# A change to a kernel

A Trainium2 kernel in raw Bass. Each change is traced through the code before it is run; then its result is given, and at the end why.

## The kernel

This version passes the check below. Parts that the changes do not touch are left out, as marked.

~~~python
import concourse.bass as bass
from concourse import mybir
from contextlib import ExitStack
def attention_layers(nc, x, ctx_nat, ctx_tr, self_mask, ctx_mask, front, dec, out):
    f32, f32r, i32 = mybir.dt.float32, mybir.dt.float32r, mybir.dt.int32
    ALU, ACT, AX = mybir.AluOpType, mybir.ActivationFunctionType, mybir.AxisListType
    ds = bass.ds
    B, S, E = x.shape
    _, S2, C = ctx_nat.shape
    L, _, HDIM = dec["sa_q"].shape
    P = 128
    EK = E // P
    D = 64
    H = HDIM // D
    HC = HDIM // P
    FC = dec["ff_w1"].shape[2] // P
    NB = 2
    PAIRS = B // NB
    T2 = NB * S
    KJ = 3
    KR = S2 // KJ
    G = 4
    GB = H // G
    SG = NB * GB
    NH = NB * H
    V2 = HDIM // 512
    S2E = S2 + S2 % 2
    FRONT_SCALE = float(E) ** -0.5
    SCALE = float(D) ** -0.5
    MASKED = -1.0e9 / SCALE
# ... lines 31 to 41 stand in the diff
    QC = {"proj0": V2, "proj1": 1 + V2, "tr0": 0, "tr1": 0}
    QC_SETS = (("proj0", "proj1"), ("tr0", "tr1"))
    QC_FILLS = HALF // 2
    Q_END = 1 + V2 + QC_FILLS + HC
    CV_FILLS = HALF // 2
    CA_OUT = Q_END + CV_FILLS
    FF_OUT = CA_OUT + 1 + FC // 2
    PROBS = 6
    ROWS = H * S
    TB = ROWS // P
    NT = NB * TB
# ... lines 53 to 62 left out
    DUOS = SG // 2
    KEY_STEPS = {t: c for c, t in enumerate((1, 2, 3, 4, 6, 7, 9, 10))}
    QUERY_STEPS = {t: c for c, t in enumerate((14, 16, 17, 19, 21, 23, NT, NT + 2))}
# ... lines 66 to 73 stand in the diff
    SUM_BANKS = ("sum0", "sum1", "tr0", "tr1")
    BEFORE_SUMS = {"sum0": 1 + HALF, "sum1": 1 + HALF, "tr0": QC_FILLS, "tr1": QC_FILLS}
    MAIN = {"proj0": V2 + QC_FILLS + HC + CV_FILLS + 1 + FC // 2 + 1, "proj1": FF_OUT + 1, "score0": (SG + NT) // 2,
# ... lines 77 to 87 stand in the diff
            self.part, self.it, self.n = part, it, {}
            self.self_0 = NT if part == 2 else 0
            self.tr_0 = QC_FILLS + HALVES if part == 2 else 0
        def base(self, name):
            if self.part == FRONT_LOOP:
                return 0
            if self.part == START:
                return FRONT[name]
            return FRONT[name] + BETWEEN.get(name, 0) + self.it * MAIN[name]
        def at(self, name, k):
            return self.base(name) + k
        def emptied(self, name, k):
            return self.base(name) + k + 1
        def next(self, name):
            self.n[name] = self.n.get(name, 0) + 1
            return self.n[name] - 1
        def check(self):
            want = (FRONT, BETWEEN, MAIN)[self.part]
            for name, n in self.n.items():
                assert n == want[name], (name, n, want[name])
# ... lines 108 to 110 left out
    with scope:
        def sb(name, shape, dt=f32):
            return scope.enter_context(nc.sbuf_tensor(name, shape, dt))
        def in_one_place(name, name_r, shape, dt=f32, dt_r=f32r):
            with nc.sbuf_tensor(name, shape, dt) as first:
                pass
            return first, sb(name_r, shape, dt_r)
        def sem(name):
            return scope.enter_context(nc.semaphore(name))
        ident = sb("ident", [P, P])
        eps = sb("eps", [S, 2, NB])
        minus_half = sb("minus_half", [S, NB])
        t_all = sb("t_all", [S, B, E])
        ctxT = sb("ctxT", [P, B * S2])
# ... lines 125 to 136 stand in the diff
        pre = sb("pre", [P, 2, EK])
        o_bias = sb("o_bias", [S, 3, E])
        tw = sb("tw", [S, NB, E])
        stats = sb("stats", [S, NB, 6])
        mv2 = sb("mv", [S, NU, NB, 2])
        mv = mv2[:, 0]
# ... lines 143 to 152 stand in the diff
        qcaT = oT
        qcT, qc_high = in_one_place("qcT", "qc_high", [P, NB, ROWS])
        before_low, qc_low = in_one_place("before_low", "qc_low", [P, NB, ROWS])
# ... lines 156 to 159 left out
        qT = before_low[:, 0, :].rearrange("p (c t) -> p c t", c=HC)
        prob = sb("prob", [P, PROBS, G * S])
        pT = sb("pT", [P, 2, HT, S2B])
# ... lines 163 to 170 stand in the diff
        smask = sb("smask", [S, NB, S], i32)
        sbias = sb("sbias", [S, NB, S])
        cmask, cbias = in_one_place("cmask", "cbias", [P, NB, S2], i32, f32)
# ... lines 174 to 179 left out
        fw = [q_flat[:, 0:FW], q_flat[:, FW:2 * FW], oT[:, :, :].rearrange("p c t -> p (c t)")[:, 0:FW]]
        fwq = [a[:, 0:EK * E].rearrange("p (k n) -> p k n", k=EK) for a in fw]
# ... lines 182 to 189 stand in the diff
        k_end, q_end = NB * EK * S2, NB * EK * S2 + EK * T2
        def by_chunk(a):
# ... lines 192 to 210 left out
        banks = {n: scope.enter_context(nc.psum_tensor(n, [P, 512], f32))
                 for n in ("proj0", "proj1", "score0", "score1", "tr0", "tr1", "sum0", "sum1")}
        ready = {n: sem(f"{n}_ready") for n in banks}
        taken = {n: sem(f"{n}_taken") for n in banks if "score" not in n}
        setup_ids = sem("setup_ids")
        setup_done = sem("setup_done")
        front_loaded = [sem(f"front_loaded{n}") for n in range(3)]
        rows_loaded = sem("rows_loaded")
        x_loaded = sem("x_loaded")
        fmask_loaded = sem("fmask_loaded")
        ctx_loaded = sem("ctx_loaded")
        smask_loaded = sem("smask_loaded")
        cmask_loaded = sem("cmask_loaded")
        smask_used = sem("smask_used")
# ... lines 225 to 231 stand in the diff
        stats_ready = sem("stats_ready")
        rstd_ready = sem("rstd_ready")
        tn_ready = sem("tn_ready")
        resid_ready = sem("resid_ready")
        negmax_ready = sem("negmax_ready")
        exp_ready = sem("exp_ready")
        rtotal_ready = sem("rtotal_ready")
        prob_ready = sem("prob_ready")
        turned = sem("turned")
        pool_passed = sem("pool_passed")
        split_ready = sem("split_ready")
        high_ready = sem("high_ready")
# ... lines 244 to 250 stand in the diff
        CTX_DMAS = GROUPS * (NB + 1)
        ROW_DMAS = 7
        block = scope.enter_context(nc.Block())
        @block.sync
        def _(sp):
# ... lines 256 to 259 left out
            def load_pair_ctx4(p):
                whole = KB - 1
                for g in range(GROUPS):
                    for b in range(NB):
                        sp.dma_start(ctx4[g * R:(g + 1) * R, b, 0:whole, :],
                                     ctx_nat[ds(p * NB + b, 1), 0:whole * R].rearrange("o (j k) c -> k (o j) c", k=R))\
                            .then_inc(ctx_loaded, 16)
                    sp.dma_start(ctx4[g * R:g * R + KEYS[whole], :, whole, :],
                                 ctx_nat[ds(p * NB, NB), whole * R:S2].rearrange("b k c -> k b c")).then_inc(ctx_loaded, 16)
# ... lines 269 to 272 left out
                sp.dma_start(smask[:, :, :], self_mask[ds(p * NB, NB)].rearrange("b q k -> q b k")).then_inc(smask_loaded, 16)
            def load_pair_cmask(p):
# ... lines 275 to 299 stand in the diff
                for n, name in enumerate(("pre_g", "pre_b")):
                    sp.dma_start(pre[:, n, :], dec[name][ds(l, 1)].rearrange("o p k -> p (o k)"))\
                        .then_inc(loaded["small"], 16)
                sp.dma_start(o_bias[:, 2, :], dec["ff_b2"][ds(l, 1)].partition_broadcast(S)).then_inc(loaded["small"], 16)
            def load_out_bias(n, name, l):
                sp.dma_start(o_bias[:, n, :], dec[name][ds(l, 1)].partition_broadcast(S)).then_inc(loaded[name], 16)
# ... lines 306 to 326 left out
            for n, name in enumerate(("norm_g", "norm_b")):
                sp.dma_start(norm[:, n, :], dec[name]).then_inc(rows_loaded, 16)
# ... lines 329 to 350 stand in the diff
                next_layer, layer_after = (min((it + n) // PAIRS, L - 1) for n in (1, 2))
                next_p = (p + 1) % PAIRS
                new_layer = p == PAIRS - 1 and l < L - 1
                if new_layer:
                    sp.wait_ge(resid_ready, at.at("resid", 1))
                    load_out_bias(0, "sa_ob", l + 1)
# ... lines 357 to 388 stand in the diff
        @block.gpsimd
        def _(pool):
# ... lines 391 to 396 left out
            pool.memset(kT[:, 0, :], 0.0).then_inc(setup_ids, 1)
# ... lines 398 to 404 left out
            def inverse_std(at, which, u=0):
                k = at.next("stats")
                pool.wait_ge(stats_ready, at.at("stats", k + 1))
                pool.tensor_tensor(veps[:, u], mv2[:, u, :, 1], eps[:, which, :], ALU.add).then_inc(pool_step, 1)
                pool.wait_ge(pool_step, at.at("pool", at.next("pool") + 1))
                pool.tensor_tensor(rstd2[:, u], veps[:, u], minus_half[:, :], ALU.pow).then_inc(rstd_ready, 1)
            def add_bias(bias, tw=tw):
# ... lines 412 to 422 stand in the diff
                name = FRONT_TR[u % 2]
# ... lines 424 to 474 stand in the diff
                    for i in range(NT):
                        row = prob[:, i % PROBS, 0:S2]
# ... lines 477 to 486 stand in the diff
                    pool.wait_ge(tn_ready, at.at("tn", 2 * NB))
                    pool.wait_ge(loaded["small"], (l + 1) * (16 * SMALL))
                    add_bias(o_bias[:, 2, :])
                    for g in range(4, 7):
# ... lines 491 to 500 stand in the diff
            def fill(at, name):
                if name in taken:
                    pe.wait_ge(taken[name], at.emptied(name, at.next(name)))
                return banks[name]
            def done(ins, name):
                ins.then_inc(ready[name], 1)
# ... lines 507 to 538 left out
            for n in range(3):
# ... lines 540 to 560 left out
                def front_scores(u):
                    for b in range(NB):
# ... lines 563 to 566 left out
                        if k >= NB:
                            if (k - NB) // (NU * NB) == 1:
                                pe.wait_ge(exp_ready, at.at("exp", k - NB + 1))
# ... lines 570 to 590 left out
                if n != 1:
                    for u in range(NU):
                        for b in range(NB):
                            name = f"tr{b}"
                            pe.wait_ge(prob_ready, at.at("prob", (n * NU + u) * NB + b + 1))
# ... lines 596 to 604 left out
                for u in range(NU):
                    for b in range(NB):
                        if n != 1:
                            pe.wait_ge(taken[f"tr{b}"], at.emptied(f"tr{b}", before.get(f"tr{b}", 0) + u + 1))
                        else:
                            pe.wait_ge(prob_ready, at.at("prob", (n * NU + u) * NB + b + 1))
# ... lines 611 to 627 left out
                if n != 1:
                    for u in range(NU):
                        pe.wait_ge(taken["proj0"], at.emptied("proj0", before["proj0"] + u + 1))
                        out_rows(at, [faT[u][:, e, :] for e in range(EK)], [fwo[n][:, e, :] for e in range(EK)])
            at.check()
            pe.wait_ge(front_done, PAIRS)
            def normed(at, n, name, a=tn):
                pe.wait_ge(tn_ready, at.at("tn", NB * (n + 1)))
                transposes_of(at, a, name)
            def projected(at, name, w, m, c):
                project(at, name, [w[:, k, c * P:(c + 1) * P] for k in range(EK)], [m[:, k, :] for k in range(EK)])
            def projected_in_parts(at, name, w, high, low, c):
# ... lines 640 to 656 stand in the diff
            def emptied(at, *names):
                for name in names:
                    pe.wait_ge(taken[name], at.emptied(name, at.n[name]))
            def values(at, banks_of_values, tokens=(tnT_next_high, tnT_next_high, tnT_next_low),
                       weights_of=[w_vq_parts[:, n, :, :] for n in (0, 1, 0)]):
                for i in banks_of_values:
                    b, n = i // V2, i % V2
                    col = n * 512
                    project(at, f"proj{n % 2}", [a[:, k, b * S:(b + 1) * S] for a in tokens for k in range(EK)],
                            [w[:, k, col:col + 512] for w in weights_of for k in range(EK)])
            OUT_SLOTS = ("sum1", "proj1")
            def self_scores(at, duo):
                b, c = heads_of(duo)
                pe.wait_ge(negmax_ready, at.at("negmax", at.self_0 + 2 * duo))
                for n in range(G):
                    for h in range(2):
                        rows = slice(h * D, (h + 1) * D)
                        ins = pe.matmul(banks[f"score{h}"][0:S, n * S:(n + 1) * S], qT[rows, c + n, b * S:(b + 1) * S],
                                        kT[rows, c + n, b * S:(b + 1) * S], start=True, stop=True)
                        if n == G - 1:
                            done(ins, f"score{h}")
            def self_transposes(at, g):
                k = at.self_0 + g
                pe.wait_ge(prob_ready, at.at("prob", k + 1))
# ... lines 681 to 685 left out
            def self_sums(at, duo):
# ... lines 687 to 695 left out
                done(ins, f"sum{duo % 2}")
# ... lines 697 to 703 stand in the diff
            emptied(at, "proj0", "proj1")
            self_scores(at, 0)
            chunked(at, w_vq[:, 1, :, :], tnT_next, range(G, HC))
# ... lines 707 to 709 left out
            pe.wait_ge(loaded["first_w_v"], 16)
# ... lines 711 to 727 left out
            for l in range(L):
                for p in range(PAIRS):
                    it = l * PAIRS + p
                    next_layer = min(l + (p + 1) // PAIRS, L - 1)
                    at = Place(MAIN_LOOP, it)
                    def weights(name):
# ... lines 734 to 762 stand in the diff
                                pe.wait_ge(taken[f"sum{h}"], at.emptied(f"sum{h}", (SUM_Q + c) // 2 + 1))
                            names = QC_SETS[c // 2 % 2]
                            upper, lower = (fill(at, name) for name in names)
# ... lines 766 to 773 left out
                    pe.wait_ge(ctx_loaded, 16 * PAIRS + (it + 1) * (16 * CTX_DMAS))
                    pe.wait_ge(split_ready, it + 1)
                    for t in range(END):
                        if t < NT:
# ... lines 778 to 787 left out
                            high, low = (a[:, b, tile] for a in (qc_high, qc_low))
                            project(at, f"score{t % 2}", [high, high, low], [ctx_parts[:, n, b, :] for n in (0, 1, 0)])
                        if t in KEY_STEPS:
                            c = KEY_STEPS[t]
                            if c == 0:
                                pe.wait_ge(loaded["w_k"], (next_layer + 1) * 16)
# ... lines 794 to 801 stand in the diff
                            if piece == 0:
                                pe.wait_ge(turned, at.at("turned", HT * (m + 1)))
                                sum_banks = [fill(at, name) for name in SUM_BANKS]
# ... lines 805 to 812 left out
                        if t == SCORE_0:
                            for i in range(2):
                                pe.wait_ge(taken[f"proj{i}"], at.emptied(f"proj{i}", at.n[f"proj{i}"] - 1 + i))
# ... lines 816 to 838 left out
                    self_sums(at, 0)
# ... lines 840 to 854 stand in the diff
                            self_transposes(at, g)
                            if g == 5:
                                normed(at, 2, "proj0", tn_next)
# ... lines 858 to 863 left out
        def _(act):
            def filled(at, name):
                act.wait_ge(ready[name], at.at(name, at.next(name) + 1))
# ... lines 867 to 878 left out
            for n in range(3):
                def front_query(u):
                    bank = filled(at, "proj0")
                    plus(fqT[u][:, 0, :], bank[:, 0:T2], fcol[:, n, 0, 0:1]).then_inc(taken["proj0"], 1)
                def front_keys(u):
                    for b in range(NB):
                        bank = filled(at, "proj0")
                        plus(fkT[u][:, b, 0, :], bank[:, 0:S2], fcol[:, n, 1, 0:1]).then_inc(taken["proj0"], 1)
# ... lines 887 to 901 left out
                for u in range(NU):
                    name = FRONT_TR[u % 2]
                    bank = filled(at, name)
                    copy(ftnT[u][:, :, :].rearrange("p k t -> p (k t)"), bank[:, 0:EK * T2]).then_inc(taken[name], 1)
# ... lines 906 to 918 left out
                for u in range(NU):
                    bank = filled(at, "sum0")
                    copy(fcT[u][:, 0:S], bank[:, 0:S]).then_inc(taken["sum0"], 1)
                if n != 1:
# ... lines 923 to 929 stand in the diff
                                         scale=scale_bias[:, 0, k:k + 1], bias=scale_bias[:, 1, k:k + 1])
                    if to_parts:
                        ins.then_inc(tn_full_ready, 1)
                if to_parts:
                    act.wait_ge(tn_full_ready, EK * at.at("tn_high", at.next("tn_high") + 1))
                    act.sem_inc(taken[name], 1)
                else:
                    ins.then_inc(taken[name], 1)
# ... lines 938 to 948 left out
            def chunk(at, o, n, func=ACT.Copy, **kw):
                bank = filled(at, "proj0")
                act.activation(o, bank[0:o.shape[0], 0:n], func, **kw).then_inc(taken["proj0"], 1)
            def values(at, b):
                chunk(at, v[:, b, 0:512], 512)
# ... lines 954 to 960 left out
            def attended(at, duo):
                b, c = heads_of(duo)
                bank = filled(at, "sum0")
                copy(oT[:, c:c + G, b * S:(b + 1) * S], bank[:, 0:G * S].rearrange("p (n s) -> p n s", n=G))\
# ... lines 965 to 971 stand in the diff
                for c in range(half, half + G, 2):
# ... lines 973 to 982 left out
            self_exponentials(at, 5)
# ... lines 984 to 990 stand in the diff
            at.check()
            for l in range(L):
                for p in range(PAIRS):
# ... lines 994 to 1000 stand in the diff
                        first = c // 2 * G + c % 2
                        copy(heads(qc_high, first), banks[name][:, 0:2 * T2].rearrange("p (n b s) -> p n b s", n=2, b=NB))\
                            .then_inc(high_ready, 1)
                    for n in range(0, HC + 2, 2):
                        if n < HC:
                            bank = filled(at, "sum0")
                            copy(qcaT[:, n, :], bank[:, 0:T2]).then_inc(taken["sum0"], 1)
# ... lines 1008 to 1031 left out
                    chunk(at, oT[:, 4:6, :].rearrange("p c t -> p (c t)"), 2 * T2)
                    self_exponentials(at, 2)
                    self_exponentials(at, 3)
# ... lines 1035 to 1041 stand in the diff
                            self_exponentials(at, 4, range(c, c + 2))
                        chunk(at, hT[:, c, :], T2, ACT.Relu, bias=f_b1[:, c:c + 1])
                        if c < FC // 2:
                            self_exponentials(at, 5, range(c, c + 2))
                        else:
# ... lines 1047 to 1053 stand in the diff
        @block.vector
        def _(dve):
            def filled(at, name):
                dve.wait_ge(ready[name], at.at(name, at.next(name) + 1))
# ... lines 1058 to 1077 left out
            def wait_rstd(at):
                dve.wait_ge(rstd_ready, at.at("stats", at.next("stats") + 1))
# ... lines 1080 to 1084 left out
            for n in range(3):
                def front_query(u):
                    bank = filled(at, "proj1")
                    plus(fqT[u][:, 1, :], bank[:, 0:T2], fcol[:, n, 0, 1:2]).then_inc(taken["proj1"], 1)
# ... lines 1089 to 1151 left out
                    dve.tensor_copy(fcT[u][:, S:T2], bank[:, 0:S]).then_inc(taken["sum1"], 1)
# ... lines 1153 to 1178 left out
            def normed(at, a, o=tn):
                wait_rstd(at)
                for b in range(NB):
                    normalise(o[:, b, :], a, b).then_inc(tn_ready, 1)
            def parts_of_normed(at, full, high, low):
                done = at.at("tn_high", at.next("tn_high") + 1)
                for k in range(EK):
                    dve.wait_ge(tn_full_ready, EK * (done - 1) + k + 1)
                    ins = dve.tensor_copy(high[:, k, :], full[:, k, :])
                ins.then_inc(tn_high_ready, 1)
                gate(tn_high_ready, done)
                dve.tensor_tensor(low[:, :, :], full[:, :, :], high[:, :, :].bitcast(f32), ALU.subtract).then_inc(tn_low_ready, 1)
            def chunk(at, o, n):
                bank = filled(at, "proj1")
                dve.tensor_copy(o, bank[0:o.shape[0], 0:n]).then_inc(taken["proj1"], 1)
            def values(at, b):
                chunk(at, v[:, b, 512:1024], 512)
# ... lines 1196 to 1200 left out
            def self_reciprocals(at, g):
                cols = slice(G * g, G * g + G)
# ... lines 1203 to 1224 left out
            def attended(at, duo):
                b, c = heads_of(duo)
                bank = filled(at, "sum1")
                dve.tensor_copy(oT[:, c:c + G, b * S:(b + 1) * S], bank[:, 0:G * S].rearrange("p (n s) -> p n s", n=G))\
                    .then_inc(taken["sum1"], 1)
# ... lines 1230 to 1271 left out
            for l in range(L):
                for p in range(PAIRS):
                    it = l * PAIRS + p
                    at = Place(MAIN_LOOP, it)
                    next_tokens = t_all[:, ds((p + 2) % PAIRS * NB, NB), :]
                    def residual(o, with_statistics=True, between=None):
                        dve.wait_ge(resid_ready, at.at("resid", at.next("resid") + 1))
# ... lines 1279 to 1288 left out
                    dve.wait_ge(cmask_loaded, (it + 1) * 16)
                    dve.tensor_scalar(cbias[:, :, :], cmask[:, :, :], 0.0, MASKED, ALU.is_equal, ALU.mult)\
                        .then_inc(cbias_written, 1)
                    gate(cbias_written, it + 1)
# ... lines 1293 to 1299 stand in the diff
                        name = QC_SETS[c // 2 % 2][c % 2]
                        first = c // 2 * G + c % 2
                        dve.wait_ge(high_ready, at.at("high", c + 1))
                        dve.tensor_tensor(heads(qc_low, first), banks[name][:, 0:2 * T2].rearrange("p (n b s) -> p n b s", n=2, b=NB),
                                          heads(qc_high, first).bitcast(f32), ALU.subtract).then_inc(taken[name], 1)
                    for n in range(1, HC + 3, 2):
                        if n < HC:
                            bank = filled(at, "sum1")
                            dve.tensor_copy(qcaT[:, n, :], bank[:, 0:T2]).then_inc(taken["sum1"], 1)
# ... lines 1309 to 1318 left out
                    for t in range(NT + TURN_LAG):
# ... lines 1320 to 1329 left out
                        if 0 <= t - 1 < NT:
                            col = G * SG + t - 1
                            dve.wait_ge(exp_ready, at.at("exp", t))
                            dve.reciprocal(rtotal[:, col:col + 1], total[:, col:col + 1]).then_inc(rtotal_ready, 1)
                        if 0 <= t - TURN_LAG < NT:
# ... lines 1335 to 1339 left out
                            dve.wait_ge(prob_ready, at.at("prob", i + 1))
                            dve.transpose(pT[:, m % 2, i % HT, :], prob[:, i % PROBS, 0:S2B]).then_inc(turned, 1)
# ... lines 1342 to 1359 left out
                    residual(tw, between=lambda: self_reciprocals(at, 3))
# ... lines 1361 to 1367 stand in the diff
                        bank = filled(at, "proj1")
                        dve.tensor_scalar(hT[:, c, :], bank[:, 0:T2], f_b1[:, c:c + 1], 0.0, ALU.add, ALU.max)\
# ... lines 1370 to 1390 left out
_DECODER = ["sa_kv", "sa_q", "sa_ow", "sa_ob", "ca_kv", "ca_q", "ca_ow", "ca_ob", "ff_w1", "ff_b1", "ff_w2", "ff_b2",
            "pre_g", "pre_b", "norm_g", "norm_b"]
_COLUMNS = ("bq", "bk", "bv", "ff_b1", "pre_g", "pre_b", "norm_g", "norm_b")
_FRONT = [["Wq", "bq", "Wk", "bk", "Wv", "bv", "Wo", "bo"], ["Wq", "bq", "Wk", "bk", "Wv", "bv", "gamma", "beta"],
          ["Wq", "bq", "Wk", "bk", "Wv", "bv", "Wo", "bo"]]
def kernel(**inputs):
# ... lines 1397 to 1402 left out
    def give(name, a):
        a = _np.ascontiguousarray(a)
        arrays[name] = a
        return nc.dram_tensor(name, a.shape, _mybir.dt.from_np(a.dtype), kind="ExternalInput").ap()
# ... lines 1407 to 1413 left out
    dec = {n: give(n, (columns if n in _COLUMNS else _np.asarray)(inputs["L3_xattn_" + n])) for n in _DECODER}
# ... lines 1415 to 1423 left out
~~~

## The check

Each version is built for the chip and then run in the instruction-level simulator with its race detector on. The run must end, and the outputs must be finite and agree with the reference within bounds. A version can fail by a data race, a semaphore race, a deadlock, NaN or inf, wrong values, a read of memory that it has not written, or a refusal by the build. The simulator fills memory that was never written with NaN and refuses most reads of bytes that still belong to an earlier tile.

## Change 1, to the kernel above

~~~diff
--- before.py
+++ after.py
@@ -31,11 +31,12 @@
     NU = PAIRS
     assert B == NU * NB and NU % 2 == 0
     FRONT_TR = ("proj0", "sum0")
+    IN_PARTS = [(l, name) for l in range(L) for name in ("sa_q", "sa_v")]
+    ROUNDS_OF_PARTS = EK * len(IN_PARTS)
+    PARTS_BEFORE_NORM = EK * 8
     FRONT = {"proj0": 14 * NU - 3 * NU // 2, "proj1": 14 * NU, "score0": 3 * NU, "score1": 3 * NU, "tr0": 2 * NU,
              "tr1": 2 * NU, "sum0": 3 * NU + 3 * NU // 2, "sum1": 3 * NU, "stats": NU, "tn": NU, "resid": 2 * NU, "negmax": 3 * NB * NU,
-             "exp": 3 * NB * NU, "prob": 3 * NB * NU, "rtotal": 0, "turned": 0, "dve": (4 * NB + 3) * NU, "pool": NU, "high": 0, "tn_high": 0, "tn_low": 0}
-    CUT = 256
-    CUTS = EK * HDIM // CUT
+             "exp": 3 * NB * NU, "prob": 3 * NB * NU, "rtotal": 0, "turned": 0, "dve": (4 * NB + 3) * NU, "pool": NU + ROUNDS_OF_PARTS, "high": 0, "tn_high": 0}
     SELF_MASKED = -1.0e30
     HALF = HC // 2
     SA_OUT = 0
@@ -66,8 +67,6 @@
     SUM_STEPS = {HT * m + t: (m, i) for m in range(HALVES - 1) for i, t in enumerate((11, 13, 15))}
     SUM_STEPS.update({NT + 4 + i: (HALVES - 1, i) for i in range(PIECES)})
     TAKE_STEPS = {HT * m + 16: m for m in range(HALVES - 2)}
-    Q_CUT_STEPS = range(1, 1 + CUTS)
-    F_CUT_STEPS = range(12, 12 + CUTS)
     SCORE_0 = NT + 1
     END = NT + 4 + PIECES
     SUM_Q = 2
@@ -77,11 +76,10 @@
             "score1": (SG + NT) // 2, "tr0": QC_FILLS + HALVES + SG // 2, "tr1": QC_FILLS + HALVES + SG // 2,
             "sum0": 1 + HALF + HALVES + DUOS // 2, "sum1": 1 + HALF + HALVES + 1 + DUOS // 2 + 1,
             "stats": 3, "tn": 3 * NB, "resid": 3, "negmax": SG + NT, "exp": SG + NT,
-            "prob": SG + NT, "rtotal": SG + NT, "turned": NT, "dve": 3, "pool": 4 + 4 * CUTS, "high": HC,
-            "tn_high": 3, "tn_low": 3}
+            "prob": SG + NT, "rtotal": SG + NT, "turned": NT, "dve": 3, "pool": 4, "high": HC, "tn_high": 1}
     BETWEEN = {"proj0": 2 + V2 + HC, "proj1": V2 + HC, "score0": SG // 2, "score1": SG // 2, "tr0": SG // 2, "tr1": SG // 2,
                "sum0": DUOS // 2, "sum1": DUOS // 2, "stats": 2, "tn": 2 * NB, "negmax": SG, "exp": SG, "prob": SG,
-               "rtotal": SG, "dve": 2, "pool": 2 + CUTS // 2, "tn_high": 1, "tn_low": 1}
+               "rtotal": SG, "dve": 2, "pool": 2, "tn_high": 1}
     FRONT_LOOP, START, MAIN_LOOP = range(3)
     class Place:
         def __init__(self, part, it=0):
@@ -125,12 +123,13 @@
         ctx4 = sb("ctx4", [P, NB, KB, C])
         ctx_parts = sb("ctx_parts", [P, 2, NB, S2E], f32r)
         w_vq, w_vq_parts = in_one_place("w_vq", "w_vq_parts", [P, 2, EK, HDIM])
-        w_cf, w_cf_parts = in_one_place("w_cf", "w_cf_parts", [P, 2, EK, HDIM])
         w_k = sb("w_k", [P, EK, HDIM])
         w_o = sb("w_o", [P, HC, E])
+        c_q = sb("c_q", [P, EK, HDIM])
         c_kT = sb("c_kT", [P, HC, C])
         c_v = sb("c_v", [P, HDIM])
         c_o = sb("c_o", [P, HC, E])
+        f_1 = sb("f_1", [P, EK, FC * P])
         f_2 = sb("f_2", [P, FC, E])
         f_b1 = sb("f_b1", [P, FC])
         norm = sb("norm", [P, 2, EK])
@@ -143,10 +142,10 @@
         veps = sb("veps", [S, NU, NB])
         rstd2 = sb("rstd", [S, NU, NB])
         rstd = rstd2[:, 0]
-        tnT, tnT_high = in_one_place("tnT", "tnT_high", [P, EK, T2])
+        tnT = sb("tnT", [P, EK, T2])
         tnT_next, tnT_next_high = in_one_place("tnT_next", "tnT_next_high", [P, EK, T2])
         tnT_next_low = sb("tnT_next_low", [P, EK, T2], f32r)
-        kT, kT_parts = in_one_place("kT", "kT_parts", [P, HC, T2])
+        kT = sb("kT", [P, HC, T2])
         v_all = sb("v", [P, NB * HDIM])
         v = v_all[0:S, :].rearrange("p (b n) -> p b n", b=NB)
         oT = sb("oT", [P, HC, T2])
@@ -163,8 +162,8 @@
         probT = pT[0:KR, 0, :, :].rearrange("p t k -> p (t k)")[:, 0:2 * KJ * G * S]\
             .rearrange("p (n j s) -> p n j s", n=2, j=KJ)
         tnT_next_full = pT[:, 1, HT - 2:HT, :].rearrange("p t k -> p (t k)")[:, 0:EK * T2].rearrange("p (k t) -> p k t", k=EK)
-        tnT_full_1, tnT_low_1 = kT[:, 0:EK, :], kT_parts[:, 0:EK, :]
-        tnT_full_2, tnT_low_2 = (a[:, 1, 0:EK * T2].rearrange("p (k t) -> p k t", k=EK) for a in (before_low, qc_low))
+        stored_parts = {key: nc.dram_tensor(f"{key[1]}_parts_{key[0]}", [P, 2, EK, HDIM], f32, kind="Internal").ap()
+                        for key in IN_PARTS}
         negmax = sb("negmax", [P, G * SG + NT])
         total = sb("total", [P, G * SG + NT])
         rtotal = sb("rtotal", [P, G * SG + NT])
@@ -182,8 +181,8 @@
         fwo = [a[:, EK * E:2 * EK * E].rearrange("p (k n) -> p k n", k=EK) for a in fw]
         fwk = [a[:, 2 * EK * E:2 * EK * E + E] for a in fw]
         fwv = [a[:, 2 * EK * E + E:FW] for a in fw]
-        f2_flat, co_flat, wo_flat, kT_flat = (a[:, :, :].rearrange("p k n -> p (k n)") for a in (f_2, c_o, w_o, kT))
-        f1_flat, cq_flat = (w_cf[:, n, :, :].rearrange("p k n -> p (k n)") for n in range(2))
+        f1_flat, f2_flat, co_flat, cq_flat, wo_flat, kT_flat = (
+            a[:, :, :].rearrange("p k n -> p (k n)") for a in (f_1, f_2, c_o, c_q, w_o, kT))
         low_0, low_1 = before_low[:, 0, :], before_low[:, 1, :]
         pT_rest = pT[:, 1, :, :].rearrange("p t k -> p (t k)")
         prob_flat = prob[:, :, :].rearrange("p i k -> p (i k)")
@@ -225,7 +224,7 @@
         cbias_written = sem("cbias_written")
         front_done = sem("front_done")
         loaded = {n: sem(f"{n}_loaded") for n in
-                  ("w_q", "w_k", "w_v", "first_w_v", "w_o", "c_q", "c_kT", "c_v", "c_o", "f_1", "f_2", "small", "sa_ob", "ca_ob")}
+                  ("w_q", "w_k", "w_v", "first_w_q", "first_w_v", "raw", "w_o", "c_q", "c_kT", "c_v", "c_o", "f_1", "f_2", "small", "sa_ob", "ca_ob")}
         dve_step = sem("dve_step")
         pool_step = sem("pool_step")
         passed = sem("passed")
@@ -244,7 +243,8 @@
         tn_full_ready = sem("tn_full_ready")
         tn_high_ready = sem("tn_high_ready")
         tn_low_ready = sem("tn_low_ready")
-        cut_ready = {n: sem(f"{n}_cut_ready") for n in ("w_v", "w_q", "c_q", "f_1")}
+        parts_ready = sem("parts_ready")
+        parts_stored = sem("parts_stored")
         stored = sem("stored")
         SMALL = 4
         FRONT_DMAS = (8, 6, 7)
@@ -275,25 +275,30 @@
                 sp.dma_start(cmask[:, :, :], ctx_mask[ds(p * NB, NB)].partition_broadcast(P)).then_inc(cmask_loaded, 16)
             def chunks(a, l):
                 return a[ds(l, 1)].rearrange("o (k p) n -> p (o k) n", p=P)
+            whole_of = {"sa_q": dec["sa_q"], "sa_v": dec["sa_kv"][:, :, HDIM:2 * HDIM]}
             def load_w_k(l):
                 sp.dma_start(w_k[:, :, :], chunks(dec["sa_kv"][:, :, 0:HDIM], l)).then_inc(loaded["w_k"], 16)
-            def load_w_v(l, part=1, name="w_v"):
-                sp.dma_start(w_vq[:, part, :, :], chunks(dec["sa_kv"][:, :, HDIM:2 * HDIM], l)).then_inc(loaded[name], 16)
-            def load_w_q(l):
-                sp.dma_start(w_vq[:, 1, :, :], chunks(dec["sa_q"], l)).then_inc(loaded["w_q"], 16)
+            def load_parts(l, which, name):
+                sp.dma_start(w_vq[:, :, :, :], stored_parts[l, which]).then_inc(loaded[name], 16)
+            def load_raw(i):
+                (l, which), k = IN_PARTS[i // EK], i % EK
+                sp.dma_start(w_vq[:, 1, k, :], whole_of[which][l, k * P:(k + 1) * P, :]).then_inc(loaded["raw"], 16)
+            def store_parts(i):
+                k = i % EK
+                sp.wait_ge(parts_ready, i + 1)
+                sp.dma_start(stored_parts[IN_PARTS[i // EK]][:, :, k, :], w_vq[:, :, k, :]).then_inc(parts_stored, 16)
+                sp.wait_ge(parts_stored, 16 * (i + 1))
             def load_w_o(l):
                 sp.dma_start(w_o[:, :, :], chunks(dec["sa_ow"], l)).then_inc(loaded["w_o"], 16)
             def load_ca(l):
                 sp.dma_start(c_kT[:, :, :], chunks(dec["ca_kT"], l)).then_inc(loaded["c_kT"], 16)
                 sp.dma_start(c_v[:, :], dec["ca_kv"][ds(l, 1), :, HDIM:2 * HDIM].rearrange("o c n -> c (o n)"))\
                     .then_inc(loaded["c_v"], 16)
-            def load_c_q(l):
-                sp.dma_start(w_cf[:, 1, :, :], chunks(dec["ca_q"], l)).then_inc(loaded["c_q"], 16)
-            def load_c_o(l):
+            def load_c_q_o(l):
+                sp.dma_start(c_q[:, :, :], chunks(dec["ca_q"], l)).then_inc(loaded["c_q"], 16)
                 sp.dma_start(c_o[:, :, :], chunks(dec["ca_ow"], l)).then_inc(loaded["c_o"], 16)
-            def load_f_1(l):
-                sp.dma_start(w_cf[:, 1, :, :], chunks(dec["ff_w1"], l)).then_inc(loaded["f_1"], 16)
-            def load_f_2(l):
+            def load_ff(l):
+                sp.dma_start(f_1[:, :, :], chunks(dec["ff_w1"], l)).then_inc(loaded["f_1"], 16)
                 sp.dma_start(f_2[:, :, :], chunks(dec["ff_w2"], l)).then_inc(loaded["f_2"], 16)
             def load_small(l):
                 sp.dma_start(f_b1[:, :], dec["ff_b1"][ds(l, 1)].rearrange("o p k -> p (o k)")).then_inc(loaded["small"], 16)
@@ -329,22 +334,27 @@
             load_pair_smask(0)
             for u in range(NU):
                 load_pair_fmask(u)
-            load_w_q(0)
             load_w_k(0)
-            load_w_v(0, 0, "first_w_v")
             load_ca(0)
             load_out_bias(0, "sa_ob", 0)
             load_out_bias(1, "ca_ob", 0)
             load_small(0)
+            for i in range(EK):
+                load_raw(i)
+            for i in range(ROUNDS_OF_PARTS):
+                store_parts(i)
+                if i + EK < ROUNDS_OF_PARTS:
+                    load_raw(i + EK)
+            for part, which, name in ((1, "sa_q", "first_w_q"), (0, "sa_v", "first_w_v")):
+                sp.dma_start(w_vq[:, part, :, :], chunks(whole_of[which], 0)).then_inc(loaded[name], 16)
             sp.wait_ge(front_done, PAIRS)
             load_w_o(0)
-            load_c_q(0)
-            load_c_o(0)
+            load_c_q_o(0)
             load_pair_cmask(0)
-            sp.wait_ge(ready["proj1"], Place(START).at("proj1", G // 2 + G // 2 + (HC - G) // 2))
-            load_w_v(0)
+            sp.wait_ge(ready["proj1"], Place(START).at("proj1", HC + V2))
+            load_parts(0, "sa_v", "w_v")
             load_pair_ctx4(0)
-            load_f_2(0)
+            load_ff(0)
             for it in range(L * PAIRS):
                 at = Place(MAIN_LOOP, it)
                 l, p = it // PAIRS, it % PAIRS
@@ -357,32 +367,27 @@
                     sp.wait_ge(ready["proj1"], at.at("proj1", SA_OUT + 1))
                     load_w_o(l + 1)
                 sp.wait_ge(ready["proj1"], at.at("proj1", SA_OUT + 1 + V2))
-                load_w_q(next_layer)
+                load_parts(next_layer, "sa_q", "w_q")
                 sp.wait_ge(smask_used, it + 1)
                 load_pair_smask(next_p)
-                sp.wait_ge(ready["sum1"], at.at("sum1", 1 + HALF))
-                load_f_1(l)
                 if new_layer:
                     sp.wait_ge(resid_ready, at.at("resid", 2))
                     load_out_bias(1, "ca_ob", l + 1)
                 if it == L * PAIRS - 1:
                     break
                 sp.wait_ge(ready["proj1"], at.at("proj1", Q_END))
-                load_w_v(layer_after)
+                load_parts(layer_after, "sa_v", "w_v")
                 if p == PAIRS - 2 and l < L - 1:
                     load_w_k(l + 1)
                 sp.wait_ge(ready["proj1"], at.at("proj1", CA_OUT + 1))
                 load_pair_cmask(next_p)
-                sp.wait_ge(ready["proj1"], at.at("proj1", FF_OUT))
-                load_c_q(next_layer)
+                load_pair_ctx4(next_p)
                 if new_layer:
                     load_ca(l + 1)
-                    load_c_o(l + 1)
-                load_pair_ctx4(next_p)
-                if new_layer:
+                    load_c_q_o(l + 1)
                     sp.wait_ge(taken["proj1"], at.emptied("proj1", FF_OUT + 1))
                     load_small(l + 1)
-                    load_f_2(l + 1)
+                    load_ff(l + 1)
             sp.wait_ge(taken["proj1"], Place(MAIN_LOOP, L * PAIRS).emptied("proj1", 0))
             sp.dma_start(out.rearrange("b s e -> s b e"), t_all[:, :, :]).then_inc(stored, 16)
             sp.wait_ge(stored, 16)
@@ -412,11 +417,20 @@
                 pool.tensor_tensor(tw[:, :, :], tw[:, :, :], bias.unsqueeze(1).broadcast_to([S, NB, E]), ALU.add)\
                     .then_inc(resid_ready, 1)
             pool.wait_ge(rows_loaded, 16 * ROW_DMAS)
+            def parts_of_weights(at, i):
+                k = i % EK
+                pool.wait_ge(loaded["raw"], 16 * (i + 1))
+                pool.tensor_copy(w_vq_parts[:, 0, k, :], w_vq[:, 1, k, :]).then_inc(pool_step, 1)
+                pool.wait_ge(pool_step, at.at("pool", at.next("pool") + 1))
+                pool.tensor_tensor(w_vq_parts[:, 1, k, :], w_vq[:, 1, k, :], w_vq_parts[:, 0, k, :].bitcast(f32), ALU.subtract)\
+                    .then_inc(parts_ready, 1)
             at = Place(FRONT_LOOP)
             for u in range(NU):
                 name = FRONT_TR[u % 2]
                 pool.wait_ge(ready[name], at.at(name, u // 2 + 1))
                 add_bias(fbias[0:S, 0, :], ftw[u])
+            for i in range(PARTS_BEFORE_NORM):
+                parts_of_weights(at, i)
             for u in range(NU):
                 inverse_std(at, 1, u)
             for u in range(NU):
@@ -424,51 +438,34 @@
                 before = {"proj0": 9 * NU - NU, "sum0": 2 * NU + NU}[name]
                 pool.wait_ge(ready[name], at.at(name, before + u // 2 + 1))
                 add_bias(fbias[0:S, 1, :], ftw[u])
+            for i in range(PARTS_BEFORE_NORM, ROUNDS_OF_PARTS):
+                parts_of_weights(at, i)
             def normalise_group(at, g):
                 k = at.self_0 + g
                 pr = prob[0:S, k % PROBS, :].rearrange("p (h k) -> p h k", h=G)
                 pool.wait_ge(rtotal_ready, at.at("rtotal", k + 1))
                 pool.tensor_tensor(pr, pr, rtotal[0:S, G * g:G * g + G].unsqueeze(2).broadcast_to([S, G, S]), ALU.mult)\
                     .then_inc(prob_ready, 1)
-            def cut(at, name, i, times):
-                raw, parts = (w_vq, w_vq_parts) if name in ("w_v", "w_q") else (w_cf, w_cf_parts)
-                k, cols = i % EK, slice(i // EK * CUT, (i // EK + 1) * CUT)
-                if i == 0:
-                    pool.wait_ge(loaded[name], times * 16)
-                pool.tensor_copy(parts[:, 0, k, cols], raw[:, 1, k, cols]).then_inc(pool_step, 1)
-                pool.wait_ge(pool_step, at.at("pool", at.next("pool") + 1))
-                pool.tensor_tensor(parts[:, 1, k, cols], raw[:, 1, k, cols], parts[:, 0, k, cols].bitcast(f32), ALU.subtract)\
-                    .then_inc(cut_ready[name], 1)
             at = Place(START)
             inverse_std(at, 0)
             inverse_std(at, 0)
             for g in range(SG):
                 normalise_group(at, g)
-            pool.wait_ge(ready["proj1"], at.at("proj1", HC + V2))
-            for i in range(CUTS // 2):
-                cut(at, "w_v", i, 1)
             at.check()
             for l in range(L):
                 for p in range(PAIRS):
-                    it = l * PAIRS + p
-                    at = Place(MAIN_LOOP, it)
+                    at = Place(MAIN_LOOP, l * PAIRS + p)
                     pool.wait_ge(loaded["sa_ob"], (l + 1) * 16)
                     pool.wait_ge(taken["proj1"], at.emptied("proj1", 0))
                     pool.tensor_tensor(tw[:, :, :], t_all[:, ds(p * NB, NB), :],
                                        o_bias[:, 0, :].unsqueeze(1).broadcast_to([S, NB, E]), ALU.add).then_inc(resid_ready, 1)
-                    for i in range(CUTS // 2, CUTS):
-                        cut(at, "w_v", i, it + 1)
                     whole = ctxT[:, ds(p * (NB * S2), NB * S2)].rearrange("p (b s) -> p b s", b=NB)
                     pool.tensor_copy(ctx_parts[:, 0, :, 0:S2], whole).then_inc(pool_step, 1)
                     pool.wait_ge(pool_step, at.at("pool", at.next("pool") + 1))
                     pool.sem_inc(pool_passed, 1)
                     pool.tensor_tensor(ctx_parts[:, 1, :, 0:S2], whole, ctx_parts[:, 0, :, 0:S2].bitcast(f32), ALU.subtract)\
                         .then_inc(split_ready, 1)
-                    for i in range(CUTS - 2):
-                        cut(at, "c_q", i, it + 1)
                     inverse_std(at, 0)
-                    for i in range(CUTS - 2, CUTS):
-                        cut(at, "c_q", i, it + 1)
                     pool.wait_ge(tn_ready, at.at("tn", NB))
                     pool.wait_ge(loaded["ca_ob"], (l + 1) * 16)
                     add_bias(o_bias[:, 1, :])
@@ -477,10 +474,6 @@
                         pool.wait_ge(rtotal_ready, at.at("rtotal", i + 1))
                         pool.tensor_tensor(row, row, rtotal[:, G * SG + i:G * SG + i + 1].broadcast_to([P, S2]),
                                            ALU.mult).then_inc(prob_ready, 1)
-                        if i in Q_CUT_STEPS:
-                            cut(at, "w_q", i - Q_CUT_STEPS[0], it + 2)
-                        if i in F_CUT_STEPS:
-                            cut(at, "f_1", i - F_CUT_STEPS[0], it + 1)
                     for g in range(4):
                         normalise_group(at, g)
                     inverse_std(at, 0)
@@ -491,10 +484,6 @@
                         normalise_group(at, g)
                     inverse_std(at, 0)
                     normalise_group(at, 7)
-                    if it == L * PAIRS - 1:
-                        break
-                    for i in range(CUTS // 2):
-                        cut(at, "w_v", i, it + 2)
                     at.check()
         @block.tensor
         def _(pe):
@@ -640,17 +629,6 @@
                 cols = slice(c * P, (c + 1) * P)
                 project(at, name, [w[:, n, k, cols] for n in (0, 1, 0) for k in range(EK)],
                         [m[:, k, :] for m in (high, high, low) for k in range(EK)])
-            def first_projected_in_parts(at, names, w, high, low, k_low):
-                opened = [fill(at, name) for name in names]
-                for part, a in ((0, high), (1, high), (0, low)):
-                    if a is low:
-                        pe.wait_ge(tn_low_ready, k_low)
-                    for c, (name, bank) in enumerate(zip(names, opened)):
-                        for k in range(EK):
-                            ins = pe.matmul(bank[:, 0:T2], w[:, part, k, c * P:(c + 1) * P], a[:, k, :],
-                                            start=part == 0 and k == 0 and a is high, stop=a is low and k == EK - 1)
-                        if a is low:
-                            done(ins, name)
             def chunked(at, w, m, chunks):
                 for c in chunks:
                     projected(at, f"proj{c % 2}", w, m, c)
@@ -697,7 +675,7 @@
             at = Place(START)
             normed(at, 0, "proj0")
             emptied(at, "proj0")
-            pe.wait_ge(loaded["w_q"], 16)
+            pe.wait_ge(loaded["first_w_q"], 16)
             chunked(at, w_vq[:, 1, :, :], tnT_next, range(G))
             pe.wait_ge(loaded["w_k"], 16)
             chunked(at, w_k, tnT_next, range(G))
@@ -734,29 +712,23 @@
                         pe.wait_ge(loaded[name], (l + 1) * 16)
                     pe.wait_ge(taken["proj0"], at.emptied("proj0", 0))
                     pe.wait_ge(tn_high_ready, at.at("tn_high", 0))
-                    pe.wait_ge(tn_low_ready, at.at("tn_low", 0))
-                    pe.wait_ge(cut_ready["w_v"], it * CUTS + CUTS // 2)
+                    pe.wait_ge(tn_low_ready, at.at("tn_high", 0))
+                    pe.wait_ge(loaded["w_v"], (it + 1) * 16)
                     values(at, (0,))
                     for i in range(2):
                         pe.wait_ge(taken[f"sum{i}"], at.emptied(f"sum{i}", 0))
                     weights("w_o")
                     out_rows(at, [oT[:, c, :] for c in range(HC)], [w_o[:, c, :] for c in range(HC)], slots=OUT_SLOTS)
-                    values(at, (2,))
-                    pe.wait_ge(cut_ready["w_v"], (it + 1) * CUTS)
-                    values(at, (1,))
+                    values(at, (2, 1))
                     normed(at, 0, "sum0")
                     values(at, (3,))
-                    pe.wait_ge(tn_high_ready, at.at("tn_high", 1))
+                    weights("c_q")
                     emptied(at, "sum0")
                     weights("c_kT")
                     for n in range(0, HC + 4, 2):
                         if n < HC:
-                            pe.wait_ge(cut_ready["c_q"], it * CUTS + (n + 2) * CUTS // HC)
-                            if n == 0:
-                                first_projected_in_parts(at, ("sum0", "sum1"), w_cf_parts, tnT_high, tnT_low_1, at.at("tn_low", 1))
-                            else:
-                                projected_in_parts(at, "sum0", w_cf_parts, tnT_high, tnT_low_1, n)
-                                projected_in_parts(at, "sum1", w_cf_parts, tnT_high, tnT_low_1, n + 1)
+                            projected(at, "sum0", c_q, tnT, n)
+                            projected(at, "sum1", c_q, tnT, n + 1)
                         c = n - 2
                         if 0 <= c < HC:
                             for h in range(2):
@@ -794,8 +766,8 @@
                             projected(at, f"proj{c % 2}", w_k, tnT_next_full, c)
                         if t in QUERY_STEPS:
                             c = QUERY_STEPS[t]
-                            if c % 2 == 0:
-                                pe.wait_ge(cut_ready["w_q"], it * CUTS + (c + 2) * CUTS // HC)
+                            if c == 0:
+                                pe.wait_ge(loaded["w_q"], (it + 1) * 16)
                             projected_in_parts(at, f"proj{c % 2}", w_vq_parts, tnT_next_high, tnT_next_low, c)
                         if t in SUM_STEPS:
                             m, piece = SUM_STEPS[t]
@@ -840,15 +812,13 @@
                     normed(at, 1, "proj0")
                     self_transposes(at, 2)
                     self_transposes(at, 3)
-                    pe.wait_ge(cut_ready["f_1"], (it + 1) * CUTS)
-                    pe.wait_ge(tn_high_ready, at.at("tn_high", 2))
+                    weights("f_1")
                     emptied(at, "proj0")
-                    first_projected_in_parts(at, ("proj0", "proj1"), w_cf_parts, tnT_high, tnT_low_2, at.at("tn_low", 2))
+                    chunked(at, f_1, tnT, (0, 1))
                     self_sums(at, 1)
-                    for c in range(2, FC):
-                        if c == 4:
-                            self_scores(at, 3)
-                        projected_in_parts(at, f"proj{c % 2}", w_cf_parts, tnT_high, tnT_low_2, c)
+                    chunked(at, f_1, tnT, (2, 3))
+                    self_scores(at, 3)
+                    chunked(at, f_1, tnT, range(4, FC))
                     weights("f_2")
                     def between():
                         for g in range(4, 8):
@@ -923,7 +893,7 @@
                     for u in range(NU):
                         bank = filled(at, "proj0")
                         plus(faT[u][:, 0, :], bank[:, 0:T2], fcol[:, n, 2, 0:1]).then_inc(taken["proj0"], 1)
-            def normed(at, o, scale_bias, name, to_parts=True):
+            def normed(at, o, scale_bias, name, to_parts=False):
                 bank = filled(at, name)
                 for k in range(EK):
                     ins = act.activation(o[:, k, :], bank[:, k * T2:(k + 1) * T2], ACT.Identity,
@@ -965,7 +935,7 @@
                     .then_inc(taken["sum0"], 1)
             at = Place(START)
             act.wait_ge(rows_loaded, 16 * ROW_DMAS)
-            normed(at, tnT_next, norm, "proj0", False)
+            normed(at, tnT_next[:, :, :], norm, "proj0")
             for half in (0, G):
                 for c in range(half, half + G, 2):
                     queries(at, c)
@@ -984,7 +954,7 @@
             self_probabilities(at, 2)
             self_exponentials(at, 6)
             self_exponentials(at, 7)
-            normed(at, tnT_next_full, norm, "proj0")
+            normed(at, tnT_next_full, norm, "proj0", True)
             self_probabilities(at, 4)
             attended(at, 2)
             self_probabilities(at, 6)
@@ -994,7 +964,7 @@
                     at = Place(MAIN_LOOP, l * PAIRS + p)
                     values(at, 0)
                     values(at, 1)
-                    normed(at, tnT_full_1, norm, "sum0")
+                    normed(at, tnT, norm, "sum0")
                     def upper_part(c):
                         name = QC_SETS[c // 2 % 2][c % 2]
                         act.wait_ge(ready[name], at.at(name, QC[name] + c // 4 + 1))
@@ -1035,7 +1005,7 @@
                     self_probabilities(at, 0)
                     attended(at, 0)
                     act.wait_ge(loaded["small"], (l + 1) * (16 * SMALL))
-                    normed(at, tnT_full_2, pre, "proj0")
+                    normed(at, tnT, pre, "proj0")
                     self_probabilities(at, 2)
                     for c in range(0, FC, 2):
                         if c < FC // 2:
@@ -1047,7 +1017,7 @@
                             self_exponentials(at, 6, range(c - FC // 2, c - FC // 2 + 2))
                     self_exponentials(at, 7)
                     self_probabilities(at, 4)
-                    normed(at, tnT_next_full, norm, "proj0")
+                    normed(at, tnT_next_full, norm, "proj0", True)
                     self_probabilities(at, 6)
                     attended(at, 2)
                     assert at.n["proj0"] == MAIN["proj0"] and at.n["tr0"] == MAIN["tr0"] and at.n["sum0"] == MAIN["sum0"]
@@ -1293,7 +1263,6 @@
                     residual(tw)
                     normed(at, tw)
                     values(at, 0)
-                    parts_of_normed(at, tnT_full_1, tnT_high, tnT_low_1)
                     values(at, 1)
                     new_smask(it + 1)
                     def lower_part(c):
@@ -1361,7 +1330,6 @@
                     self_probabilities(at, 1)
                     normed(at, tw)
                     self_maxima(at, 4)
-                    parts_of_normed(at, tnT_full_2, tnT_high, tnT_low_2)
                     self_probabilities(at, 3)
                     self_maxima(at, 5)
                     def hidden(c):
~~~

### Trace

**1. Hunks in order.**
- Constants: `IN_PARTS`, `ROUNDS_OF_PARTS`, `PARTS_BEFORE_NORM` arrive. `CUT`, `CUTS` and `tn_low` go. The `pool` count changes.
- Cut steps go. MAIN and BETWEEN counts become `pool` 4 and 2, `tn_high` 1 and 1.
- SBUF: `w_cf` is replaced by `c_q` and `f_1`. `tnT` and `kT` lose their f32r twins.
- `stored_parts` arrives, internal DRAM, one `[P, 2, EK, HDIM]` per key.
- The flat views are rebound.
- Semaphores: `first_w_q`, `raw`, `parts_ready`, `parts_stored` arrive; `cut_ready` goes.
- Sync queue: `load_parts`, `load_raw`, `store_parts`, `load_c_q_o`, `load_ff`, with a new front loop and new load positions.
- Pool: `parts_of_weights` in the front replaces `cut`.
- PE: waits move to `w_v`, `w_q`, `c_q`, `f_1`; c_q and f_1 become plain projections.
- ACT: `normed` writes `tnT` and defaults to no parts.
- DVE: two `parts_of_normed` calls are dropped.

**2. Sizes.** `v[:, b, 512:1024]` and `V2 = HDIM // 512` give HDIM 1024 and HC 8. In the front, ACT writes `fqT[u][:, 0, :]` from proj0 and DVE writes `fqT[u][:, 1, :]` from proj1, which makes EK 2. The removed `w_cf` is 2·2·1024·4 = 16384 bytes. `c_q` is 8192, and `f_1` is 8192 because ff_w1 used to fill `w_cf[:, 1]`. Growth is zero.

**3. Do the pool counts agree?** The front does NU `inverse_std` steps and ROUNDS_OF_PARTS copies, one `pool_step` each, matching `NU + ROUNDS_OF_PARTS`. START has two `inverse_std`. MAIN has three plus the `ctx_parts` copy, which is 4. All counts match. PARTS_BEFORE_NORM is 16 and needs 2L of at least 8; L is not printed, so a smaller L is not assumed.

**4. Are the tn_high counts sound?** ACT calls `normed(..., True)` once in START and once per MAIN trip. PE at it = 0 waits for `tn_high_ready` and `tn_low_ready` at base 0 + 1 + 0 = 1, and at it = 5 for 6. Both semaphores rise once per `parts_of_normed`. The remaining DVE calls are in unprinted lines, but the two dropped calls account for the fall from 3 to 1.

**5. Plain `tnT`.** ACT's last activation increments `taken["sum0"]`, and PE runs `emptied(at, "sum0")` before `projected(at, "sum0", c_q, tnT, n)`. For the feed-forward, `emptied(at, "proj0")` precedes `chunked(at, f_1, tnT, (0, 1))`. The overwrite follows a transpose fill that PE issues after the earlier reads of `tnT`. The Trainium skill, in its TensorE page, says matmuls complete in program order, so those reads are over. This closes.

**6. Are the w_vq overwrites in the main part ordered?** `load_parts(0, "sa_v", "w_v")` waits for proj1 at HC + V2 = 10, which is the whole BETWEEN count of proj1: eight projections and two value fills. Old pool writes to part 0 waited for the same value. In a MAIN trip proj1 takes one output fill, then values 1 and 3. The wait `SA_OUT + 1 + V2` = 3 therefore follows value 3, the last reader, before the sa_q load. The reload of sa_v waits for `Q_END`, which includes the last query projection, c = 7 on proj1; c = 6 precedes it in PE order. The waits `(it + 1) * 16` on w_v and w_q see one DMA at a time: each next load is issued only after PE passed the previous wait. No fault in that order.

**7. Layer loads.** `c_q` and `c_o` for the next layer load after `CA_OUT + 1`, `f_1` and `f_2` after `emptied("proj1", FF_OUT + 1)`. The feed-forward readers precede that emptying. The cross-attention output line is unprinted, but `CA_OUT + 1` is the proj1 output fill by its count, and `c_q`, `c_kT` and `c_v` are read earlier on PE. Nothing printed contradicts this order.

**8. DRAM and the in-place split.** Pool copies raw part 1 to part 0, waits for `pool_step`, then subtracts into part 1 and increments `parts_ready`. Sync waits for `i + 1`, stores both parts, and waits for `parts_stored` at `16 * (i + 1)`. Each store is waited for before the next one is issued, so that semaphore has one DMA in flight. `load_raw(i + EK)` reuses the slot of round i only after its store. All stores precede every `load_parts`, so no unwritten DRAM is read.

**9. Can the front block?** Sync waits on pool, pool waits on front banks and raw loads. The printed front loads are issued before the first `store_parts`, and PE's front needs no part. No cycle appears.

**10. Does the wait on `raw` identify its DMA?** The lines are `for i in range(EK): load_raw(i)`, with `.then_inc(loaded["raw"], 16)`, and on pool `pool.wait_ge(loaded["raw"], 16 * (i + 1))`. First trip: DMAs 0 and 1 are issued with nothing between them, both on `raw`, with a total of 32. Pool round 0 waits for 16. The Trainium skill's DMA page says the participating engines post their increments independently, and that two DMAs in flight on one semaphore let such a wait pass early because the later DMA's completions fill the count. So 16 can be, for example, 10 from DMA 0 and 6 from DMA 1, and pool then reads `w_vq[:, 1, 0, :]` with DMA 0 still writing.

**11. Does a later line remove the overlap?** Middle trip, i = 4: after store 4, sync issues `load_raw(6)`. Round 4 only proved raw at 80; DMA 5 may still be in flight. Pool round 5 waits for 96, and increments of 6 may help meet it. Issue on one sync queue does not put all of DMA 5's increments ahead of DMA 6's; the same skill page says completion is not FIFO per issuing engine. Last trip: `load_raw(ROUNDS_OF_PARTS - 1)` follows the store two rounds earlier, so the preceding raw load can still overlap it. Only the final wait, for the full total, is unambiguous. No printed wait separates the pairs. Other printed multi-DMA semaphores, such as `16 * ROW_DMAS` and `16 * SMALL`, are waited for at their totals.

**12. Weighing.** Counts, space, overwrite order and DRAM order hold on the printed lines. There is the intermediate wait on `raw` with two DMAs in flight, present from the first round on every schedule as an ambiguous wait. Its consequence, a data race on `w_vq[:, 1, k, :]`, is secondary. The forecast is a semaphore race reported on `raw`. Some chance of a pass remains if the simulator treats same-queue DMA increments as ordered.

Verdict before the run: it fails with a semaphore race (chance of passing: 27 in 100).

### Result

The version failed with a semaphore race.

~~~text
SemaphoreRace: Pool (I-808) waits for semaphore $133 raw_loaded >= 16, which can be met by SP (I-102) (incremented it to 16) and also by SP (I-103) (incremented it to 32): on hardware the wait may pass after either.
~~~

## Why change 1 failed

Another version passed the same check. Against the failing version (the hunks that bear on the fault; 5 others are left out):

~~~diff
--- before.py
+++ after.py
@@ -224,7 +224,7 @@
         cbias_written = sem("cbias_written")
         front_done = sem("front_done")
         loaded = {n: sem(f"{n}_loaded") for n in
-                  ("w_q", "w_k", "w_v", "first_w_q", "first_w_v", "raw", "w_o", "c_q", "c_kT", "c_v", "c_o", "f_1", "f_2", "small", "sa_ob", "ca_ob")}
+                  ("w_q", "w_k", "w_v", "first_w_q", "first_w_v", "raw0", "raw1", "w_o", "c_q", "c_kT", "c_v", "c_o", "f_1", "f_2", "small", "sa_ob", "ca_ob")}
         dve_step = sem("dve_step")
         pool_step = sem("pool_step")
         passed = sem("passed")
@@ -278,15 +278,13 @@
             whole_of = {"sa_q": dec["sa_q"], "sa_v": dec["sa_kv"][:, :, HDIM:2 * HDIM]}
             def load_w_k(l):
                 sp.dma_start(w_k[:, :, :], chunks(dec["sa_kv"][:, :, 0:HDIM], l)).then_inc(loaded["w_k"], 16)
-            def load_parts(l, which, name):
-                sp.dma_start(w_vq[:, :, :, :], stored_parts[l, which]).then_inc(loaded[name], 16)
             def load_raw(i):
                 (l, which), k = IN_PARTS[i // EK], i % EK
-                sp.dma_start(w_vq[:, 1, k, :], whole_of[which][l, k * P:(k + 1) * P, :]).then_inc(loaded["raw"], 16)
+                sp.dma_start(w_vq[:, 1, k, :], whole_of[which][l, k * P:(k + 1) * P, :]).then_inc(loaded[f"raw{k}"], 16)
             def store_parts(i):
                 k = i % EK
                 sp.wait_ge(parts_ready, i + 1)
-                sp.dma_start(stored_parts[IN_PARTS[i // EK]][:, :, k, :], w_vq[:, :, k, :]).then_inc(parts_stored, 16)
+                sp.dma_start(stored_parts[IN_PARTS[i // EK]][:, :, k, :], w_vq_parts[:, :, k, :].bitcast(f32)).then_inc(parts_stored, 16)
                 sp.wait_ge(parts_stored, 16 * (i + 1))
             def load_w_o(l):
                 sp.dma_start(w_o[:, :, :], chunks(dec["sa_ow"], l)).then_inc(loaded["w_o"], 16)
@@ -419,11 +411,13 @@
             pool.wait_ge(rows_loaded, 16 * ROW_DMAS)
             def parts_of_weights(at, i):
                 k = i % EK
-                pool.wait_ge(loaded["raw"], 16 * (i + 1))
+                pool.wait_ge(loaded[f"raw{k}"], 16 * (i // EK + 1))
                 pool.tensor_copy(w_vq_parts[:, 0, k, :], w_vq[:, 1, k, :]).then_inc(pool_step, 1)
                 pool.wait_ge(pool_step, at.at("pool", at.next("pool") + 1))
                 pool.tensor_tensor(w_vq_parts[:, 1, k, :], w_vq[:, 1, k, :], w_vq_parts[:, 0, k, :].bitcast(f32), ALU.subtract)\
                     .then_inc(parts_ready, 1)
+            def load_parts(it, which, name):
+                pool.dma_start(w_vq_parts[:, :, :, :], stored_parts[min(it // PAIRS, L - 1), which]).then_inc(loaded[name], 16)
             at = Place(FRONT_LOOP)
             for u in range(NU):
                 name = FRONT_TR[u % 2]
~~~

The message reports the wait on `raw_loaded >= 16`. Sync runs `for i in range(EK): load_raw(i)`, so two DMAs go out back to back, each with `.then_inc(loaded["raw"], 16)`. The total reaches 32. Pool's first round waits for `16 * (i + 1)` = 16. The message names I-102 and I-103 as the two increments that can meet it, likely `load_raw(0)` and `load_raw(1)`.

The deciding rule is in the Trainium skill's DMA page: engines finish independently, so with two DMAs in flight on one semaphore the wait can pass before the first has landed. That page observed stale partitions on trn2 in such a program, so a chip could be harmed too: `parts_of_weights` could split bytes of `w_vq[:, 1, 0, :]` that have not arrived. This kernel's harm is not run.

The repair makes `raw0` and `raw1`, increments `loaded[f"raw{k}"]`, and waits for `16 * (i // EK + 1)`. Round `i + EK` is loaded only after `store_parts(i)`, whose `parts_ready` wait follows pool's wait on that same semaphore. Each semaphore therefore has one DMA in flight, and the fault is cured, not silenced.

The trace in hindsight. The forecast was right. Step 10 decided it: two unwaited loads, a total of 32, a wait for 16, and the DMA page's rule. The message confirms those values. Step 11's later trips recount correctly: round 4 waits for 80, round 5 for 96, and `load_raw(6)` follows store 4. 

Steps 4, 7 and 9 lean partly on left-out lines. The result settles the doubt of step 12, whether the simulator orders increments from one queue: it does not. The secondary data race on `w_vq[:, 1, k, :]` has the same cause, and the passing version does not have it.

To carry over. When a change streams DMAs through several slots, check whether a second DMA can be in flight on a semaphore that is waited for at an intermediate multiple of 16. One semaphore per in-flight slot, each reloaded only after its wait has passed, keeps the count unambiguous.
